# Edge-index pass plus a windowed one-hot-count layer-1 aggregation, with the general path kept behind a runtime branch

A Trainium2 kernel in raw Bass, reviewed for correctness before it was run.

## The reference

~~~python
import numpy as np
import jax
import jax.numpy as jnp
def _softmax(x, axis=-1):
    return jax.nn.softmax(x, axis=axis)
def _gelu(x):
    return jax.nn.gelu(x, approximate=True)
def _silu(x):
    return jax.nn.silu(x)
def _sigmoid(x):
    return jax.nn.sigmoid(x)
def _layernorm(x, axis=-1, eps=1e-05):
    m = jnp.mean(x, axis=axis, keepdims=True)
    v = jnp.var(x, axis=axis, keepdims=True)
    return (x - m) / jnp.sqrt(v + eps)
def _scatter_add(tgt, idx, src, axis=0):
    return tgt.at[idx].add(src)
def _segment_sum(src, seg, n):
    return jax.ops.segment_sum(src, seg, n)
kernel_name = 'mk_gnn_preln_d2_gnn_r8_e0a30c'
def setup_inputs(seed: int=0):
    np.random.seed(seed)
    _w = jnp.asarray
    def _rec_inputs():
        import jax
        import jax.numpy as jnp
        _gk = jax.random.key(seed)
        x = -0.0005121 + 1.001 * jax.random.normal(jax.random.fold_in(_gk, 1), (6250, 64), jnp.float32)
        _s = jax.random.randint(jax.random.fold_in(_gk, 2), (100000,), 0, 6250, jnp.int32)
        _d = jax.random.randint(jax.random.fold_in(_gk, 3), (100000,), 0, 6250, jnp.int32)
        _loop = jnp.arange(6250, dtype=jnp.int32)
        src = jnp.concatenate([_s, _d, _loop])
        dst = jnp.concatenate([_d, _s, _loop])
        _o = jnp.argsort(dst, stable=True)
        src = src[_o]
        dst = dst[_o]
        edge_attr3_2x64 = jax.random.uniform(jax.random.fold_in(_gk, 12), (206250, 2, 64), jnp.float32, 0.0, 1)
        return (x, src, dst, edge_attr3_2x64)
    x, src, dst, edge_attr3_2x64 = _rec_inputs()
    def _L0_gnn_setup():
        import jax, jax.numpy as jnp
        import numpy as np
        N_NODES = 6250
        N_EDGES = 100000
        IN_FEAT = 64
        OUT_FEAT = 64
        key = jax.random.key(seed)
        k_h, k_src, k_dst, k_w = jax.random.split(key, 4)
        h = jax.random.normal(k_h, (N_NODES, IN_FEAT), dtype=jnp.float32)
        src = jax.random.randint(k_src, (N_EDGES,), 0, N_NODES, dtype=jnp.int64)
        dst = jax.random.randint(k_dst, (N_EDGES,), 0, N_NODES, dtype=jnp.int64)
        W = jax.random.normal(k_w, (2 * IN_FEAT, OUT_FEAT), dtype=jnp.float32) * (1.0 / np.sqrt(2 * IN_FEAT))
        b = jnp.zeros((OUT_FEAT,), dtype=jnp.float32)
        return {'h': h, 'src': src, 'dst': dst, 'W': W, 'b': b}
    _L0_gnn_all = _L0_gnn_setup()
    _L0_gnn_in = {k: v for k, v in _L0_gnn_all.items() if k in ('W', 'b')}
    del _L0_gnn_all
    def _L1_gnn_setup():
        import jax, jax.numpy as jnp
        import numpy as np
        BETA = 0.2
        GAMMA = 0.95
        N_NODES = 12500
        N_EDGES = 200000
        D = 64
        key = jax.random.key(seed)
        k1, k2, k3, k4 = jax.random.split(key, 4)
        z = jax.random.normal(k1, (N_NODES, D), dtype=jnp.float32)
        e = jax.random.uniform(k2, (N_EDGES, 2, D), dtype=jnp.float32)
        src = jax.random.randint(k3, (N_EDGES,), 0, N_NODES, dtype=jnp.int64)
        dst = jax.random.randint(k4, (N_EDGES,), 0, N_NODES, dtype=jnp.int64)
        return {'z': z, 'e': e, 'src': src, 'dst': dst}
    _L1_gnn_all = _L1_gnn_setup()
    _L1_gnn_in = {k: v for k, v in _L1_gnn_all.items() if k in ()}
    del _L1_gnn_all
    return {'x': x, 'src': src, 'dst': dst, 'edge_attr3_2x64': edge_attr3_2x64, 'L0_gnn_W': _L0_gnn_in['W'], 'L0_gnn_b': _L0_gnn_in['b']}
def reference(x, src, dst, edge_attr3_2x64, L0_gnn_W, L0_gnn_b):
    import jax
    import jax.numpy as jnp
    def _L0_gnn_ref(h, src, dst, W, b):
        import jax, jax.numpy as jnp
        import numpy as np
        N_NODES = 6250
        N_EDGES = 100000
        IN_FEAT = 64
        OUT_FEAT = 64
        msgs = h[src]
        summed = jax.ops.segment_sum(msgs, dst, num_segments=N_NODES)
        deg = jax.ops.segment_sum(jnp.ones((src.shape[0],), h.dtype), dst, num_segments=N_NODES)
        h_N = summed / jnp.maximum(deg, 1.0)[:, None]
        h_total = jnp.concatenate([h, h_N], axis=1)
        return h_total @ W + b
    def _L1_gnn_ref(z, e, src, dst):
        import jax, jax.numpy as jnp
        import numpy as np
        BETA = 0.2
        GAMMA = 0.95
        N_NODES = 12500
        N_EDGES = 200000
        D = 64
        n = z.shape[0]
        zmax = jnp.max(z, axis=-1, keepdims=True)
        e0 = e[:, 0, :]
        e1 = e[:, 1, :]
        q = GAMMA * zmax[src] * e1 + e0
        sum_q = jax.ops.segment_sum(q, dst, num_segments=n)
        sum_ac = jax.ops.segment_sum(e1, dst, num_segments=n)
        z_new = BETA * z + (1.0 - BETA) * sum_q / (sum_ac + 1e-06)
        deg = jax.ops.segment_sum(jnp.ones(dst.shape, dtype=z.dtype), dst, num_segments=n)
        return jnp.where(deg[:, None] > 0, z_new, z)
    h = jnp.maximum(_layernorm(x, axis=-1), 0.0)
    x = x + _L0_gnn_ref(h, src, dst, L0_gnn_W, L0_gnn_b)
    h = jnp.maximum(_layernorm(x, axis=-1), 0.0)
    x = x + _L1_gnn_ref(h, edge_attr3_2x64, src, dst)
    return x
_drawn_inputs = setup_inputs
def setup_inputs(seed=0):
    import zlib
    import numpy as np
    out = dict(_drawn_inputs(seed))
    spreads = {'L0_gnn_b': (0.0, 0.1)}
    factors = {}
    for name, (base, spread) in spreads.items():
        noise = np.random.default_rng([zlib.crc32(name.encode()), seed]).standard_normal(out[name].shape)
        drawn = base * np.exp(spread * noise) if base else spread * noise
        out[name] = jnp.asarray(drawn.astype(out[name].dtype))
    for name, factor in factors.items():
        out[name] = (out[name] * factor).astype(out[name].dtype)
    return out
~~~

## The kernel before

This version passed the check below.

~~~python
from contextlib import ExitStack
import concourse.bass as bass
from concourse import mybir
from concourse.alu_op_type import AluOpType as ALU
ACT = mybir.ActivationFunctionType
AX = mybir.AxisListType
F32 = mybir.dt.float32
BF16 = mybir.dt.bfloat16
I32 = mybir.dt.int32
U32 = mybir.dt.uint32
P = 128
N = 6250
E = 206250
D = 64
F2 = 2 * D
T = (N + P - 1) // P
NP = T * P
TAIL = N - (T - 1) * P
H1 = D + 1
EPS = 1e-5
BETA = 0.2
GAMMA = 0.95
GC = 125
GN = E // GC
TG = 7
assert GC * GN == E and T % TG == 0
def layernorm_relu(nc, dve, act_done, dve_done, xin, hout, tmp, stat, n):
    steps = [n]
    def step(ins):
        steps[0] += 1
        ins.then_inc(dve_done, 1)
        dve.wait_ge(dve_done, steps[0])
    mean, ssq, rstd = stat[:, 0, :], stat[:, 1, :], stat[:, 3, :]
    step(nc.vector.reduce_sum(mean, xin, AX.X))
    step(nc.vector.tensor_scalar(mean, mean, 1.0 / D, None, ALU.mult))
    step(nc.vector.tensor_tensor(hout, xin, mean.unsqueeze(2).to_broadcast([P, T, D]), ALU.subtract))
    return step, ssq, rstd
def build(nc, x, src, dst, edge, W, b, out):
    ctx = ExitStack()
    with ctx:
        def sb(name, shape, dt=F32):
            return ctx.enter_context(nc.sbuf_tensor(name, shape, dt))
        def sem(name):
            return ctx.enter_context(nc.semaphore(name))
        mem = dict(
            xs=sb("xs", [P, T, D]), h=sb("h", [P, T, H1]), tmp=sb("tmp", [P, T, D]), stat=sb("stat", [P, 4, T]),
            ident=sb("ident", [P, P]), W=sb("W_sb", [P, D]), bias=sb("bias", [P, D]),
            sums=sb("sums", [P, T, F2]), z=sb("z", [P, T]), deg=sb("deg", [P, T]), eps=sb("eps", [P, 1]))
        for name, shape in (("h_dram", [NP, H1]), ("acc1_dram", [NP, H1]), ("z_dram", [NP, 1]), ("acc2_dram", [NP, F2])):
            mem[name] = nc.dram_tensor(name, shape, F32).ap()
        prepare(nc, ctx, sem, mem, x, W, b)
        general_sums(nc, ctx, sem, sb, mem, src, dst, edge, 1)
        update_nodes(nc, ctx, sem, sb, mem)
        general_sums(nc, ctx, sem, sb, mem, src, dst, edge, 2)
        write_result(nc, ctx, sem, sb, mem, out)
def prepare(nc, ctx, sem, m, x, W, b):
    tail_zero, x_in, w_in = sem("tail_zero"), sem("x_in"), sem("w_in")
    id_zero, id_done = sem("id_zero"), sem("id_done")
    xv = x[0:(T - 1) * P, :].rearrange("(t p) f -> p t f", p=P)
    ln_dve, ln_act = sem("ln1_dve"), sem("ln1_act")
    eps_set, ones_set = sem("eps_set"), sem("ones_set")
    with nc.Block() as block:
        @block.sync
        def _(sp):
            sp.dma_start(m["xs"][:, 0:T - 1, :], xv).then_inc(x_in, 16)
            sp.wait_ge(tail_zero, 1)
            sp.dma_start(m["xs"][0:TAIL, T - 1, :], x[(T - 1) * P:N, :]).then_inc(x_in, 16)
            sp.dma_start(m["W"][:], W).then_inc(w_in, 16)
            sp.dma_start(m["bias"][:], b.rearrange("(o f) -> o f", o=1).to_broadcast([P, D])).then_inc(w_in, 16)
            sp.wait_ge(w_in, 32)
        @block.gpsimd
        def _(pool):
            nc.gpsimd.memset(m["xs"][:, T - 1, :], 0.0).then_inc(tail_zero, 1)
            nc.gpsimd.memset(m["eps"][:], EPS).then_inc(eps_set, 1)
            nc.gpsimd.memset(m["h"][:, :, D:H1], 1.0).then_inc(ones_set, 1)
            nc.gpsimd.memset(m["ident"][:], 0.0).then_inc(id_zero, 1)
            pool.wait_ge(id_zero, 1)
            nc.gpsimd.affine_select(out=m["ident"][:], in_=m["ident"][:], compare_op=ALU.not_equal, fill=1.0,
                                    base=0, pattern=[[-1, P]], channel_multiplier=1).then_inc(id_done, 1)
        @block.vector
        def _(dve):
            dve.wait_ge(x_in, 32)
            normalize_dve(nc, dve, ln_dve, ln_act, m["xs"][:], m["h"][:, :, 0:D], m)
        @block.scalar
        def _(act):
            act.wait_ge(eps_set, 1)
            normalize_act(nc, act, ln_dve, ln_act, m["h"][:, :, 0:D], m)
def normalize_dve(nc, dve, ln_dve, ln_act, xin, hout, m):
    mean, ssq, std, rstd = (m["stat"][:, i, :] for i in range(4))
    nc.vector.reduce_sum(ssq, xin, AX.X).then_inc(ln_dve, 1)
    dve.wait_ge(ln_dve, 1)
    nc.vector.tensor_scalar(mean, ssq, 1.0 / D, None, ALU.mult).then_inc(ln_dve, 1)
    dve.wait_ge(ln_dve, 2)
    nc.vector.tensor_tensor(hout, xin, mean.unsqueeze(2).to_broadcast([P, T, D]), ALU.subtract).then_inc(ln_dve, 1)
    dve.wait_ge(ln_act, 1)
    nc.vector.reduce_sum(ssq, m["tmp"][:], AX.X).then_inc(ln_dve, 1)
    dve.wait_ge(ln_act, 2)
    nc.vector.reciprocal(rstd, std).then_inc(ln_dve, 1)
    dve.wait_ge(ln_dve, 5)
    nc.vector.scalar_tensor_tensor(out=hout, in0=hout, scalar=0.0, in1=rstd.unsqueeze(2).to_broadcast([P, T, D]),
                                   op0=ALU.max, op1=ALU.mult).then_inc(ln_dve, 1)
def normalize_act(nc, act, ln_dve, ln_act, hout, m):
    act.wait_ge(ln_dve, 3)
    nc.scalar.activation(m["tmp"][:], hout, ACT.Square).then_inc(ln_act, 1)
    act.wait_ge(ln_dve, 4)
    nc.scalar.activation(m["stat"][:, 2, :], m["stat"][:, 1, :], ACT.Sqrt, bias=m["eps"][:], scale=1.0 / D).then_inc(ln_act, 1)
def general_sums(nc, ctx, sem, sb, m, src, dst, edge, layer):
    R = H1 if layer == 1 else F2
    n = f"g{layer}_"
    acc = m["acc1_dram"] if layer == 1 else m["acc2_dram"]
    idx = sb(n + "idx", [GC, 2], I32)
    dstf = sb(n + "dstf", [GC, 1])
    same = sb(n + "same", [GC, GC])
    vals = sb(n + "vals", [GC, R])
    old = sb(n + "old", [GC, R])
    new = sb(n + "new", [GC, R])
    zero = sb(n + "zero", [P, R])
    zsrc = sb(n + "zsrc", [GC, 1])
    dst_row = ctx.enter_context(nc.psum_tensor(n + "dst_row", [GC, GC], F32))
    total = ctx.enter_context(nc.psum_tensor(n + "total", [GC, R], F32))
    names = ["zeroed", "table_out", "acc_zeroed", "acc_written", "idx_in", "edge_in", "rows_in", "dst_cast", "row_ready",
             "same_ready", "vals_ready", "scaled", "sum_ready", "new_ready", "sums_in",
             "gather_begun", "scatter_begun"]
    s = {k: sem(n + k) for k in names}
    srcv = src.rearrange("(c o) -> c o", o=1)
    dstv = dst.rearrange("(c o) -> c o", o=1)
    edgev = edge.rearrange("e a f -> e (a f)")
    per_chunk_loads = 32
    rows_per_chunk = 32
    with nc.Block() as block:
        @block.sync
        def _(sp):
            if layer == 1:
                sp.dma_start(m["h_dram"].rearrange("(t p) f -> p t f", p=P), m["h"][:]).then_inc(s["table_out"], 16)
            else:
                sp.dma_start(m["z_dram"].rearrange("(t p) o -> p t o", p=P), m["z"][:].unsqueeze(2), allow_slow_non_contiguous=True).then_inc(s["table_out"], 16)
            sp.wait_ge(s["zeroed"], 1)
            sp.dma_start(acc.rearrange("(t p) f -> p t f", p=P), zero[:].unsqueeze(1).to_broadcast([P, T, R])).then_inc(s["acc_zeroed"], 16)
            sp.wait_ge(s["acc_zeroed"], 16)
            sp.wait_ge(s["table_out"], 16)
            def load(i):
                sp.dma_start(idx[:, 0:1], srcv[bass.ds(i * GC, GC), :]).then_inc(s["idx_in"], 16)
                sp.dma_start(idx[:, 1:2], dstv[bass.ds(i * GC, GC), :]).then_inc(s["idx_in"], 16)
                if layer == 2:
                    sp.dma_start(vals[:], edgev[bass.ds(i * GC, GC), :]).then_inc(s["edge_in"], 16)
            load(0)
            with sp.Fori(1, GN) as i:
                sp.wait_ge(s["acc_written"], 16 * i)
                load(i)
            sp.wait_ge(s["acc_written"], 16 * GN)
            out = m["sums"][:, :, 0:R]
            sp.dma_start(out, acc.rearrange("(t p) f -> p t f", p=P)).then_inc(s["sums_in"], 16)
            sp.wait_ge(s["sums_in"], 16)
        @block.gpsimd
        def _(pool):
            nc.gpsimd.memset(zero[:], 0.0).then_inc(s["zeroed"], 1)
            with pool.Fori(0, GN) as i:
                pool.wait_ge(s["idx_in"], 32 * i + 32)
                pool.sem_inc(s["gather_begun"], 1)
                if layer == 1:
                    pool.indirect_dma_start(vals[:], None, m["h_dram"], bass.IndirectOffsetOnAxis(idx[:, 0:1].bitcast(U32), 0)).then_inc(s["rows_in"], 16)
                else:
                    pool.indirect_dma_start(zsrc[:], None, m["z_dram"], bass.IndirectOffsetOnAxis(idx[:, 0:1].bitcast(U32), 0)).then_inc(s["rows_in"], 16)
                pool.indirect_dma_start(old[:], None, acc, bass.IndirectOffsetOnAxis(idx[:, 1:2].bitcast(U32), 0)).then_inc(s["rows_in"], 16)
                pool.wait_ge(s["new_ready"], i + 1)
                pool.sem_inc(s["scatter_begun"], 1)
                pool.indirect_dma_start(acc, bass.IndirectOffsetOnAxis(idx[:, 1:2].bitcast(U32), 0), new[:], None).then_inc(s["acc_written"], 16)
        @block.vector
        def _(dve):
            with dve.Fori(0, GN) as i:
                dve.wait_ge(s["idx_in"], 32 * i + 32)
                nc.vector.tensor_copy(dstf[:], idx[:, 1:2]).then_inc(s["dst_cast"], 1)
                dve.wait_ge(s["row_ready"], i + 1)
                nc.vector.tensor_scalar(same[:], dst_row[:], dstf[:], None, ALU.is_equal).then_inc(s["same_ready"], 1)
                dve.wait_ge(s["rows_in"], 32 * i + 32)
                if layer == 2:
                    dve.wait_ge(s["edge_in"], 16 * i + 16)
                    nc.vector.scalar_tensor_tensor(out=vals[:, 0:D], in0=vals[:, D:F2], scalar=zsrc[:], in1=vals[:, 0:D],
                                                   op0=ALU.mult, op1=ALU.add).then_inc(s["vals_ready"], 1)
                dve.wait_ge(s["sum_ready"], i + 1)
                nc.vector.tensor_tensor(new[:], total[:], old[:], ALU.add).then_inc(s["new_ready"], 1)
        @block.tensor
        def _(pe):
            with pe.Fori(0, GN) as i:
                pe.wait_ge(s["dst_cast"], i + 1)
                nc.tensor.matmul(dst_row[:], dstf[:].to_broadcast([GC, GC]), m["ident"][0:GC, 0:GC], start=True, stop=True).then_inc(s["row_ready"], 1)
                pe.wait_ge(s["same_ready"], i + 1)
                if layer == 1:
                    pe.wait_ge(s["rows_in"], 32 * i + 32)
                else:
                    pe.wait_ge(s["vals_ready"], i + 1)
                nc.tensor.matmul(total[:], same[:], vals[:], start=True, stop=True).then_inc(s["sum_ready"], 1)
def update_nodes(nc, ctx, sem, sb, m):
    cat = sb("cat", [P, TG, F2])
    catT = sb("catT", [P, TG, P])
    rdeg = sb("rdeg", [P, T])
    psT = ctx.enter_context(nc.psum_tensor("psT", [P, 8, P], F32))
    psY = ctx.enter_context(nc.psum_tensor("psY", [P, 8, D], F32))
    deg_done, rdeg_done, bias_added, h_copied, n_scaled = (sem(k) for k in ("deg_done", "rdeg_done", "bias_added", "h_copied", "n_scaled"))
    turned, turned_out, projected, x_updated = (sem(k) for k in ("turned", "turned_out", "projected", "x_updated"))
    ln_dve, ln_act, z_max = sem("ln2_dve"), sem("ln2_act"), sem("z_max")
    with nc.Block() as block:
        @block.vector
        def _(dve):
            nc.vector.tensor_copy(m["deg"][:].unsqueeze(2), m["sums"][:, :, D:H1]).then_inc(deg_done, 1)
            dve.wait_ge(deg_done, 1)
            nc.vector.tensor_scalar(rdeg[:], m["deg"][:], 1.0, None, ALU.max).then_inc(rdeg_done, 1)
            dve.wait_ge(rdeg_done, 1)
            nc.vector.reciprocal(rdeg[:], rdeg[:]).then_inc(rdeg_done, 1)
            nc.vector.tensor_tensor(m["xs"][:], m["xs"][:], m["bias"][:].unsqueeze(1).to_broadcast([P, T, D]), ALU.add).then_inc(bias_added, 1)
            dve.wait_ge(rdeg_done, 2)
            nc.vector.tensor_tensor(m["sums"][:, :, 0:D], m["sums"][:, :, 0:D], rdeg[:].unsqueeze(2).to_broadcast([P, T, D]), ALU.mult).then_inc(n_scaled, 1)
            dve.wait_ge(bias_added, 1)
            dve.wait_ge(n_scaled, 1)
            with dve.Fori(0, T // TG) as g:
                nc.vector.tensor_copy(cat[:, :, 0:D], m["h"][:, bass.ds(g * TG, TG), 0:D]).then_inc(h_copied, 1)
                nc.vector.tensor_copy(cat[:, :, D:F2], m["sums"][:, bass.ds(g * TG, TG), 0:D]).then_inc(h_copied, 1)
                dve.wait_ge(projected, g + 1)
                xg = m["xs"][:, bass.ds(g * TG, TG), :]
                nc.vector.tensor_tensor(xg, xg, psY[:, 0:TG, :], ALU.add).then_inc(x_updated, 1)
            dve.wait_ge(x_updated, T // TG)
            normalize_dve(nc, dve, ln_dve, ln_act, m["xs"][:], m["h"][:, :, 0:D], m)
            dve.wait_ge(ln_dve, 6)
            nc.vector.tensor_reduce(m["z"][:], m["h"][:, :, 0:D], AX.X, ALU.max).then_inc(z_max, 1)
            dve.wait_ge(z_max, 1)
            nc.vector.tensor_scalar(m["z"][:], m["z"][:], GAMMA, None, ALU.mult).then_inc(z_max, 1)
        @block.tensor
        def _(pe):
            with pe.Fori(0, T // TG) as g:
                pe.wait_ge(h_copied, 2 * g + 2)
                for k in range(TG):
                    last = nc.tensor.transpose(psT[:, k, :], cat[:, k, :], m["ident"][:])
                last.then_inc(turned, 1)
                pe.wait_ge(turned_out, g + 1)
                for k in range(TG):
                    last = nc.tensor.matmul(psY[:, k, :], catT[:, k, :], m["W"][:], start=True, stop=True)
                last.then_inc(projected, 1)
        @block.scalar
        def _(act):
            with act.Fori(0, T // TG) as g:
                act.wait_ge(turned, g + 1)
                nc.scalar.copy(catT[:], psT[:, 0:TG, :]).then_inc(turned_out, 1)
            normalize_act(nc, act, ln_dve, ln_act, m["h"][:, :, 0:D], m)
def write_result(nc, ctx, sem, sb, m, out):
    coef = sb("coef", [P, T])
    den, coef_done, ratio, summed, stored = (sem(k) for k in ("den", "coef_done", "ratio", "summed", "stored"))
    q, ac = m["sums"][:, :, 0:D], m["sums"][:, :, D:F2]
    h = m["h"][:, :, 0:D]
    with nc.Block() as block:
        @block.vector
        def _(dve):
            nc.vector.tensor_scalar(ac, ac, 1e-6, None, ALU.add).then_inc(den, 1)
            nc.vector.tensor_scalar(coef[:], m["deg"][:], 0.0, BETA, ALU.is_equal, ALU.max).then_inc(coef_done, 1)
            dve.wait_ge(den, 1)
            nc.vector.reciprocal(ac, ac).then_inc(den, 1)
            dve.wait_ge(coef_done, 1)
            nc.vector.tensor_tensor(h, h, coef[:].unsqueeze(2).to_broadcast([P, T, D]), ALU.mult).then_inc(coef_done, 1)
            dve.wait_ge(den, 2)
            nc.vector.scalar_tensor_tensor(out=q, in0=q, scalar=1.0 - BETA, in1=ac, op0=ALU.mult, op1=ALU.mult).then_inc(ratio, 1)
            dve.wait_ge(coef_done, 2)
            nc.vector.tensor_tensor(h, h, m["xs"][:], ALU.add).then_inc(coef_done, 1)
            dve.wait_ge(ratio, 1)
            dve.wait_ge(coef_done, 3)
            nc.vector.tensor_tensor(m["tmp"][:], h, q, ALU.add).then_inc(summed, 1)
        @block.sync
        def _(sp):
            sp.wait_ge(summed, 1)
            sp.dma_start(out[0:(T - 1) * P, :].rearrange("(t p) f -> p t f", p=P), m["tmp"][:, 0:T - 1, :]).then_inc(stored, 16)
            sp.dma_start(out[(T - 1) * P:N, :], m["tmp"][0:TAIL, T - 1, :]).then_inc(stored, 16)
            sp.wait_ge(stored, 32)
_INS = ['x', 'src', 'dst', 'edge_attr3_2x64', 'L0_gnn_W', 'L0_gnn_b']
def kernel(**inputs):
    import numpy as _np
    import concourse.bacc as _bacc
    from concourse import mybir as _mybir
    from concourse.bass_utils import run_bass_kernel_spmd as _run
    nc = _bacc.Bacc("TRN2", target_bir_lowering=False, num_devices=1)
    arrays, args = {}, []
    for name in _INS:
        a = _np.ascontiguousarray(inputs[name])
        arrays[f"in_{name}_dram"] = a
        args.append(nc.dram_tensor(f"in_{name}_dram", a.shape, _mybir.dt.from_np(a.dtype), kind="ExternalInput").ap())
    out = nc.dram_tensor("out_0_dram", (N, D), F32, kind="ExternalOutput").ap()
    build(nc, *args, out)
    r = _run(nc, [arrays], core_ids=[0])
    return r.results[0]["out_0_dram"]
~~~

## The change

The change replaces the serial gather and scatter of layer 1, which takes 1650 dependent chunks, with dense matrix work. A new pass packs each edge's source and destination into a key, finds where every group of eight destinations starts in the sorted list, and tests that the list is sorted and no group exceeds 384 edges. When the test holds, each group's keys become one-hot matrices whose product counts edges per (source, destination), and these counts are multiplied by `h` to give neighbour sums and degrees. Otherwise the previous `general_sums` runs for layer 1.

~~~diff
--- before.py
+++ after.py
@@ -23,19 +23,28 @@
 GC = 125
 GN = E // GC
 TG = 7
 assert GC * GN == E and T % TG == 0
-def layernorm_relu(nc, dve, act_done, dve_done, xin, hout, tmp, stat, n):
-    steps = [n]
-    def step(ins):
-        steps[0] += 1
-        ins.then_inc(dve_done, 1)
-        dve.wait_ge(dve_done, steps[0])
-    mean, ssq, rstd = stat[:, 0, :], stat[:, 1, :], stat[:, 3, :]
-    step(nc.vector.reduce_sum(mean, xin, AX.X))
-    step(nc.vector.tensor_scalar(mean, mean, 1.0 / D, None, ALU.mult))
-    step(nc.vector.tensor_tensor(hout, xin, mean.unsqueeze(2).to_broadcast([P, T, D]), ALU.subtract))
-    return step, ssq, rstd
+WD = 8
+WT = P // WD
+WN = T * WT
+WV = 3
+WE = WV * P
+KW = T * WD
+KS = 512
+WS = 4
+OS = 2
+BS = 4
+WNP = 7 * P
+AR, AC = 110, 1875
+LR = 375
+LN = E // LR
+assert AR * AC == E and LN * LR == E and AC % LR == 0 and KW < KS and WN < WNP
+SK = 8
+SE = SK * P
+SN = (E + SE - 1) // SE
+SW = 64
+SO = SN * SE - E
 def build(nc, x, src, dst, edge, W, b, out):
     ctx = ExitStack()
     with ctx:
         def sb(name, shape, dt=F32):
@@ -47,10 +56,20 @@
             ident=sb("ident", [P, P]), W=sb("W_sb", [P, D]), bias=sb("bias", [P, D]),
             sums=sb("sums", [P, T, F2]), z=sb("z", [P, T]), deg=sb("deg", [P, T]), eps=sb("eps", [P, 1]))
         for name, shape in (("h_dram", [NP, H1]), ("acc1_dram", [NP, H1]), ("z_dram", [NP, 1]), ("acc2_dram", [NP, F2])):
             mem[name] = nc.dram_tensor(name, shape, F32).ap()
+        m = mem
+        m["key_dram"] = nc.dram_tensor("key_dram", [E, 2], F32).ap()
+        m["start_dram"] = nc.dram_tensor("start_dram", [WNP], F32).ap()
+        m["starts"] = sb("starts", [1, WNP], I32)
+        m["irregular"] = sb("irregular", [1, 1], I32)
         prepare(nc, ctx, sem, mem, x, W, b)
-        general_sums(nc, ctx, sem, sb, mem, src, dst, edge, 1)
+        index_edges(nc, sem, mem, src, dst)
+        irregular = nc.values_load(m["irregular"][0:1, 0:1], min_val=0, max_val=4 * P)
+        with nc.If(irregular > 0):
+            general_sums(nc, ctx, sem, sb, mem, src, dst, edge, 1)
+        with nc.Else():
+            window_sums(nc, sem, mem)
         update_nodes(nc, ctx, sem, sb, mem)
         general_sums(nc, ctx, sem, sb, mem, src, dst, edge, 2)
         write_result(nc, ctx, sem, sb, mem, out)
 def prepare(nc, ctx, sem, m, x, W, b):
@@ -189,8 +208,224 @@
                     pe.wait_ge(s["rows_in"], 32 * i + 32)
                 else:
                     pe.wait_ge(s["vals_ready"], i + 1)
                 nc.tensor.matmul(total[:], same[:], vals[:], start=True, stop=True).then_inc(s["sum_ready"], 1)
+def index_edges(nc, sem, m, src, dst):
+    ctx = ExitStack()
+    with ctx:
+        def sb(name, shape, dt=F32):
+            return ctx.enter_context(nc.sbuf_tensor(name, shape, dt))
+        srca, dsta = sb("srca", [AR, AC], I32), sb("dsta", [AR, AC], I32)
+        hi8, wid, low, part = (sb(k, [AR, AC], I32) for k in ("hi8", "wid", "low", "part"))
+        pairs = sb("pairs", [AR, AC, 2])
+        follow = sb("follow", [AR, 1], I32)
+        diff = sb("diff", [AR, AC])
+        bad = sb("bad", [P, 4])
+        badsum = sb("badsum", [P, 1])
+        ones = sb("ones_col", [P, 1])
+        lastrow = sb("lastrow", [AR, AC // LR])
+        w8 = sb("w8", [P, 7])
+        w8i = sb("w8i", [P, 7], I32)
+        junk = sb("junk", [P, LN])
+        row = sb("row", [P, 7])
+        rowi = sb("rowi", [P, 7], I32)
+        looked = sb("looked", [P, 7, LR], I32)
+        lookedf = sb("lookedf", [P, 7, LR])
+        within = sb("within", [P, 7])
+        start = sb("start", [P, 7])
+        srow = sb("srow", [1, WNP])
+        sdiff = sb("sdiff", [1, WNP])
+        ps_last = ctx.enter_context(nc.psum_tensor("ps_last", [P, 8, P], F32))
+        ps_bad = ctx.enter_context(nc.psum_tensor("ps_bad", [1, 1], F32))
+        idx_in, follow_in, key_out, start_out, start_in, row_in = (sem(k) for k in ("a_idx_in", "a_follow_in", "a_key_out", "a_start_out", "a_start_in", "a_row_in"))
+        memsets, w8_made, dve, act, last_spread, bad_total, ident_used = (sem(k) for k in ("a_memsets", "a_w8_made", "a_dve", "a_act", "a_last_spread", "a_bad_total", "a_ident"))
+        RC = AC // LR
+        with nc.Block() as block:
+            @block.sync
+            def _(sp):
+                sp.dma_start(dsta[:], dst.rearrange("(p c) -> p c", c=AC)).then_inc(idx_in, 16)
+                sp.wait_ge(memsets, 1)
+                sp.dma_start(follow[0:AR - 1, :], dst.rearrange("(p c) -> p c", c=AC)[1:AR, 0:1], allow_slow_non_contiguous=True).then_inc(follow_in, 16)
+                sp.dma_start(srca[:], src.rearrange("(p c) -> p c", c=AC)).then_inc(idx_in, 16)
+                sp.wait_ge(act, 2)
+                sp.dma_start(m["key_dram"].rearrange("(p c) a -> p (c a)", c=AC), pairs[:].rearrange("p c a -> p (c a)")).then_inc(key_out, 16)
+                sp.wait_ge(key_out, 16)
+            @block.gpsimd
+            def _(pool):
+                nc.gpsimd.memset(follow[:], 1 << 20).then_inc(memsets, 1)
+                nc.gpsimd.memset(ones[:], 1.0).then_inc(memsets, 1)
+                nc.gpsimd.memset(bad[:], 0.0).then_inc(memsets, 1)
+                nc.gpsimd.iota(w8i[:], [[P * WD, 7]], base=0, channel_multiplier=WD).then_inc(w8_made, 1)
+                pool.wait_ge(dve, 5)
+                for c in range(7):
+                    pool.indirect_dma_start(looked[:, c, :], None, dst.rearrange("(r c) -> r c", c=LR), bass.IndirectOffsetOnAxis(rowi[:, c:c + 1].bitcast(U32), 0)).then_inc(row_in, 16)
+                pool.wait_ge(row_in, 112)
+            @block.vector
+            def _(v):
+                v.wait_ge(idx_in, 16)
+                nc.vector.tensor_copy(lastrow[:], dsta[:].rearrange("p (r c) -> p r c", c=LR)[:, :, LR - 1]).then_inc(dve, 1)
+                v.wait_ge(w8_made, 1)
+                nc.vector.tensor_copy(w8[:], w8i[:]).then_inc(dve, 1)
+                v.wait_ge(dve, 2)
+                v.wait_ge(last_spread, 1)
+                for c in range(7):
+                    last = nc.vector.tensor_scalar(junk[:, 0:RC * AR].rearrange("p (r c) -> p r c", c=AR), ps_last[:, 0:RC, 0:AR], w8[:, c:c + 1], None, ALU.is_lt, ALU.add, accum_out=row[:, c:c + 1])
+                    if c == 6:
+                        last.then_inc(dve, 1)
+                v.wait_ge(dve, 3)
+                nc.vector.tensor_scalar(row[:], row[:], float(LN - 1), None, ALU.min).then_inc(dve, 1)
+                v.wait_ge(dve, 4)
+                nc.vector.tensor_copy(rowi[:], row[:]).then_inc(dve, 1)
+                v.wait_ge(idx_in, 32)
+                nc.vector.tensor_scalar(wid[:], dsta[:], 3, 9, ALU.logical_shift_right, ALU.logical_shift_left).then_inc(dve, 1)
+                nc.vector.tensor_scalar(hi8[:], srca[:], 7, 3, ALU.logical_shift_right, ALU.logical_shift_left).then_inc(dve, 1)
+                nc.vector.tensor_scalar(low[:], srca[:], P - 1, None, ALU.bitwise_and).then_inc(dve, 1)
+                v.wait_ge(dve, 6)
+                nc.vector.scalar_tensor_tensor(out=part[:], in0=dsta[:], scalar=WD - 1, in1=wid[:], op0=ALU.bitwise_and, op1=ALU.bitwise_or).then_inc(dve, 1)
+                v.wait_ge(dve, 9)
+                nc.vector.tensor_tensor(part[:], part[:], hi8[:], ALU.bitwise_or).then_inc(dve, 1)
+                nc.vector.tensor_tensor(diff[:, 0:AC - 1], dsta[:, 1:AC], dsta[:, 0:AC - 1], ALU.subtract).then_inc(dve, 1)
+                v.wait_ge(follow_in, 16)
+                nc.vector.tensor_tensor(diff[:, AC - 1:AC], follow[:], dsta[:, AC - 1:AC], ALU.subtract).then_inc(dve, 1)
+                v.wait_ge(dve, 12)
+                nc.vector.tensor_reduce(badsum[0:AR, :], diff[:], AX.X, ALU.min).then_inc(dve, 1)
+                v.wait_ge(dve, 13)
+                v.wait_ge(memsets, 3)
+                nc.vector.tensor_scalar(bad[0:AR, 0:1], badsum[0:AR, :], 0.0, None, ALU.is_lt).then_inc(dve, 1)
+                v.wait_ge(row_in, 112)
+                nc.vector.tensor_copy(lookedf[:], looked[:]).then_inc(dve, 1)
+                v.wait_ge(dve, 15)
+                for c in range(7):
+                    last = nc.vector.tensor_scalar(junk[:, 0:LR], lookedf[:, c, :], w8[:, c:c + 1], None, ALU.is_lt, ALU.add, accum_out=within[:, c:c + 1])
+                    if c == 6:
+                        last.then_inc(dve, 1)
+                v.wait_ge(dve, 16)
+                nc.vector.scalar_tensor_tensor(out=start[:], in0=row[:], scalar=float(LR), in1=within[:], op0=ALU.mult, op1=ALU.add).then_inc(dve, 1)
+                v.wait_ge(start_in, 16)
+                nc.vector.tensor_tensor(sdiff[:, 0:WN], srow[:, 1:WN + 1], srow[:, 0:WN], ALU.subtract).then_inc(dve, 1)
+                v.wait_ge(dve, 18)
+                nc.vector.tensor_reduce(sdiff[:, WN:WN + 1], sdiff[:, 0:WN], AX.X, ALU.max).then_inc(dve, 1)
+                v.wait_ge(dve, 19)
+                nc.vector.tensor_scalar(bad[0:1, 1:2], sdiff[:, WN:WN + 1], float(WE), None, ALU.is_gt).then_inc(dve, 1)
+                nc.vector.tensor_scalar(m["starts"][:], srow[:], float(E - WE), None, ALU.min).then_inc(dve, 1)
+                v.wait_ge(dve, 20)
+                nc.vector.reduce_sum(badsum[:], bad[:], AX.X).then_inc(dve, 1)
+                v.wait_ge(bad_total, 1)
+                nc.vector.tensor_copy(m["irregular"][:], ps_bad[:]).then_inc(dve, 1)
+            @block.tensor
+            def _(pe):
+                pe.wait_ge(dve, 1)
+                for r in range(RC):
+                    last = nc.tensor.matmul(ps_last[:, r, 0:AR], lastrow[:, r:r + 1].to_broadcast([AR, P]), m["ident"][0:AR, 0:AR], start=True, stop=True)
+                last.then_inc(last_spread, 1)
+                pe.wait_ge(dve, 22)
+                nc.tensor.matmul(ps_bad[:], badsum[:], ones[:], start=True, stop=True).then_inc(bad_total, 1)
+            @block.scalar
+            def _(a):
+                a.wait_ge(dve, 8)
+                nc.scalar.copy(pairs[:, :, 1], low[:]).then_inc(act, 1)
+                a.wait_ge(dve, 10)
+                nc.scalar.copy(pairs[:, :, 0], part[:]).then_inc(act, 1)
+                a.wait_ge(dve, 17)
+                a.dma_start(m["start_dram"].rearrange("(c p) -> p c", p=P), start[:], allow_slow_non_contiguous=True).then_inc(start_out, 16)
+                a.wait_ge(start_out, 16)
+                a.dma_start(srow[:], m["start_dram"].rearrange("(o c) -> o c", o=1)).then_inc(start_in, 16)
+def window_sums(nc, sem, m):
+    ctx = ExitStack()
+    with ctx:
+        def sb(name, shape, dt=F32):
+            return ctx.enter_context(nc.sbuf_tensor(name, shape, dt))
+        FP16 = mybir.dt.float16
+        iota_i = sb("iota_i", [P, KW], I32)
+        iota = sb("iota", [P, KW], FP16)
+        keys = sb("keys", [P, WS, WV, 2])
+        base = sb("base", [P, WT])
+        base_i = sb("base_i", [P, WT], I32)
+        hot_src = sb("hot_src", [P, OS, WV, P], BF16)
+        hot_key = sb("hot_key", [P, OS, WV, KW], BF16)
+        counts = sb("counts", [P, 2, T, P])
+        ps_counts = [ctx.enter_context(nc.psum_tensor(f"ps_counts{k}", [P, 512], F32)) for k in range(BS)]
+        ps_sums = [ctx.enter_context(nc.psum_tensor(f"ps_sums{k}", [P, 512], F32)) for k in range(2)]
+        iotas, iota_cast, base_set = sem("w_iotas"), sem("w_iota_cast"), sem("w_base_set")
+        keys_in = [sem(f"w_keys_in{k}") for k in range(WS)]
+        hots_made, counted, counts_out, summed, sums_out = (sem(k) for k in ("w_hots_made", "w_counted", "w_counts_out", "w_summed", "w_sums_out"))
+        with nc.Block() as block:
+            @block.sync
+            def _(sp):
+                sp.sem_inc(hots_made, WS)
+                with sp.Fori(0, WN, WS) as g:
+                    _, starts = nc.values_load_multi_w_load_instructions(
+                        m["starts"][0:1, bass.ds(g, WS)], engines=[mybir.EngineType.SP], min_val=0, max_val=E - WE,
+                        skip_runtime_bounds_check_because="the starts are clamped to this range when they are computed")
+                    for k in range(WS):
+                        sp.wait_ge(hots_made, g + k + 1)
+                        sp.dma_start(keys[:, k, :, :].rearrange("p j a -> p (j a)"),
+                                     m["key_dram"][bass.ds(starts[k], WE), :].rearrange("(p j) a -> p (j a)", j=WV)).then_inc(keys_in[k], 16)
+            @block.gpsimd
+            def _(pool):
+                nc.gpsimd.iota(iota_i[:], [[1, KW]], base=0, channel_multiplier=0).then_inc(iotas, 1)
+                nc.gpsimd.iota(base_i[:], [[KS, WT]], base=0, channel_multiplier=0).then_inc(iotas, 1)
+            @block.vector
+            def _(dve):
+                dve.sem_inc(counted, OS)
+                dve.wait_ge(iotas, 2)
+                nc.vector.tensor_copy(iota[:], iota_i[:]).then_inc(iota_cast, 1)
+                nc.vector.tensor_copy(base[:], base_i[:]).then_inc(base_set, 1)
+                dve.wait_ge(iota_cast, 1)
+                with dve.Fori(0, T) as t:
+                    dve.wait_ge(base_set, t + 1)
+                    for i in range(WT):
+                        k = i % WS
+                        dve.wait_ge(keys_in[k], t * (WT // WS * 16) + (i // WS + 1) * 16)
+                        dve.wait_ge(counted, t * WT + (i + 1))
+                        for j in range(WV):
+                            nc.vector.tensor_scalar(hot_src[:, i % OS, j, :], iota[:, 0:P], keys[:, k, j, 1:2], None, ALU.is_equal)
+                            last = nc.vector.tensor_scalar(hot_key[:, i % OS, j, :], iota[:], base[:, i:i + 1], keys[:, k, j, 0:1], ALU.add, ALU.is_equal)
+                        last.then_inc(hots_made, 1)
+                    dve.wait_ge(hots_made, t * WT + (WT + WS))
+                    nc.vector.tensor_scalar(base[:], base[:], float(WT * KS), None, ALU.add).then_inc(base_set, 1)
+            @block.tensor
+            def _(pe):
+                pe.sem_inc(counts_out, BS)
+                pe.sem_inc(sums_out, 2)
+                def product(t, half):
+                    pe.wait_ge(counts_out, t * WT + (WT + BS))
+                    pe.wait_ge(sums_out, t + 1)
+                    for c in range(T):
+                        last = nc.tensor.matmul(ps_sums[half][:, 0:H1], counts[:, half, c, :], m["h"][:, c, :], start=(c == 0), stop=(c == T - 1))
+                    last.then_inc(summed, 1)
+                def count(t, half, first=False):
+                    for i in range(WT):
+                        pe.wait_ge(hots_made, t * WT + (i + 1 + WS))
+                        pe.wait_ge(counts_out, t * WT + (i + 1))
+                        for j in range(WV):
+                            last = nc.tensor.matmul(ps_counts[i % BS][:, 0:KW], hot_src[:, i % OS, j, :], hot_key[:, i % OS, j, :], start=(j == 0), stop=(j == WV - 1))
+                        last.then_inc(counted, 1)
+                        if i == 1 and not first:
+                            product(t - 1, 1 - half)
+                count(0, 0, first=True)
+                with pe.Fori(1, T, 2) as t:
+                    count(t, 1)
+                    count(t + 1, 0)
+                product(T - 1, 0)
+            @block.scalar
+            def _(act):
+                act.sem_inc(summed, 2)
+                def sums_to_sbuf(t, half):
+                    act.wait_ge(summed, t + 3)
+                    nc.scalar.copy(m["sums"][:, bass.ds(t, 1), 0:H1], ps_sums[half][:, 0:H1].unsqueeze(1)).then_inc(sums_out, 1)
+                def counts_to_sbuf(t, half, first=False):
+                    act.wait_ge(summed, t + 1)
+                    for i in range(WT):
+                        act.wait_ge(counted, t * WT + (i + 1 + OS))
+                        nc.scalar.copy(counts[:, half, :, i * WD:(i + 1) * WD], ps_counts[i % BS][:, 0:KW].rearrange("p (c d) -> p c d", d=WD)).then_inc(counts_out, 1)
+                        if i == 1 and not first:
+                            sums_to_sbuf(t - 1, 1 - half)
+                counts_to_sbuf(0, 0, first=True)
+                with act.Fori(1, T, 2) as t:
+                    counts_to_sbuf(t, 1)
+                    counts_to_sbuf(t + 1, 0)
+                sums_to_sbuf(T - 1, 0)
 def update_nodes(nc, ctx, sem, sb, m):
     cat = sb("cat", [P, TG, F2])
     catT = sb("catT", [P, TG, P])
     rdeg = sb("rdeg", [P, T])
~~~

## The check

The check is the build for the chip, then a run in the instruction-level simulator with its race detector on. The run must end, and the outputs must be finite and agree with the reference within bounds. The ways it can end:

A. it passes
B. a data race: two accesses to the same memory (SBUF, PSUM or DRAM) that nothing orders, a PSUM bank conflict among them
C. a semaphore race: a wait that different increments can meet, or an increment or clear that is not ordered with a wait and can change what the wait sees
D. deadlock or hang: instructions wait on each other for ever, whether the build finds the cycle, the simulator stops, or the run times out
E. NaN or inf turns up in an output or on the way
F. wrong values: finite, but they differ from the reference by more than the check allows
G. a read of memory that was never written or still holds another tile's data, or an access out of bounds
H. the build refuses the kernel: no space, an operand or instruction that the hardware rules do not allow, or a check of the builder such as low-precision accumulation
I. the chip stops the program with an error

## The review, before the run

**Least trusted place: `idx_in` in `index_edges`.** SP issues the `dsta` load with `.then_inc(idx_in, 16)`. It then passes `sp.wait_ge(memsets, 1)`, issues the `follow` load, and issues the `srca` load with another `.then_inc(idx_in, 16)`. Nothing on SP waits for `dsta` to land in between.

The vector engine does `v.wait_ge(idx_in, 16)` and copies `lastrow` out of `dsta`. Up to 32 increments are then possible while 16 are required. The Trainium skill's DMA page says one queue does not complete in FIFO order, and that early per-engine completions of a later DMA can fill an earlier DMA's count. So the wait for 16 does not identify the `dsta` load. The later `v.wait_ge(idx_in, 32)` is sound but comes after the read.

Every older wait on a shared DMA semaphore asks for the whole total (`x_in` 32, `w_in` 32, `rows_in` 32 per trip). `edge_in`, `follow_in` and `keys_in[k]` are kept separate. This wait breaks that pattern. It stays safe only if the detector orders completions on one queue.

**Second doubt: `junk`.** Seven `tensor_scalar` instructions write it back to back, and only the seventh increments `dve`. This is a write-after-write on one in-order engine, and nobody reads `junk`. The `row` and `within` columns are disjoint, and the last completion covers them.

**`dve` counts.** The increments number 1 to 23. `rowi` is 5, `low` 8, the finished `part` 10, `within` 16, `start` 17, `badsum` 22. The waits in pool (5), scalar (8, 10, 17) and tensor (1, 22) match. Each same-engine read of a fresh result waits. `ones` reaches PE through `v.wait_ge(memsets, 3)` and `dve` 22.

**Index arithmetic.** `w8[p,c]` is 8(128c+p). `row` counts the 375-edge rows whose last destination is smaller, clamped to 549. `row*375+within` gives 206250 for windows past the end. Starts are clamped to E-384. The largest key is about 400263, below 2^24. Windows average 264 edges with a spread near 16, so 384 is not reached and the `Else` branch runs.

**Window pipeline, with w = 16t+i.**
- Keys: SP waits `hots_made >= w+1` with 4 credits, so slot w-4 is consumed. The DVE wait of 64t+16(i//4+1) equals 16(w//4+1). The next DMA on that slot is ordered after it.
- Hot slots: `counted >= w+1` with 2 credits means w-2 is multiplied.
- Count banks: `counts_out >= w+1` with 4 credits means w-4 is copied.
- `counts` halves: ACT waits `summed >= t+1` with 2 credits, so product t-2 is done.
- Sum banks: `sums_out >= t+1` means sums t-2 are copied.
- `product(t-1)` follows window 1 on PE, and `sums_to_sbuf(t-1)` sits at the same place on ACT. No cycle appears. `Fori(1, T, 2)` covers t=1..48, and the final product is 48.
- The initial `sem_inc` credits precede the other engine's first increment through the dependency chain.

**`base`.** It is updated only after all sixteen hot pairs complete, and it is guarded by `base_set`.

**Space.** SBUF peaks near 167 KB per partition. If PSUM allocations take whole banks, two kept from `general_sums` plus six fill exactly eight. The older `psT` after two small tensors suggests some alignment. About 85 named semaphores are used.

**Initialisation and numerics.** `sums[:, :, 0:65]` is written for all 49 tiles, and later columns are not read before layer 2. Padding sources have count zero against finite `h`. One-hots are exact in BF16, `iota` up to 391 is exact in FP16, and counts and products are fp32.

**Builder risks.** These are `nc.Else()`, `accum_out` with `op1=ALU.add`, and `scalar_tensor_tensor` with an integer bitwise immediate. Nothing in the earlier version exercises them.

Chances: A 29%, B 9%, C 45%, D 2%, E 1%, F 5%, G 2%, H 6%, I 1%.

Forecast: C.

## The result

The version failed with a semaphore race.

~~~text
SemaphoreRace: DVE (I-146) waits for semaphore $109 a_idx_in >= 16, which can be met by SP (I-107) (incremented it to 16) and also by SP (I-110) (incremented it to 32): on hardware the wait may pass after either.
~~~

## The repair

A later version passed the same check. Against the failing version:

~~~diff
--- before.py
+++ after.py
@@ -225,7 +225,7 @@
         lastrow = sb("lastrow", [AR, AC // LR])
         w8 = sb("w8", [P, 7])
         w8i = sb("w8i", [P, 7], I32)
-        junk = sb("junk", [P, LN])
+        junk = sb("junk", [P, 7, LN], BF16)
         row = sb("row", [P, 7])
         rowi = sb("rowi", [P, 7], I32)
         looked = sb("looked", [P, 7, LR], I32)
@@ -236,7 +236,7 @@
         sdiff = sb("sdiff", [1, WNP])
         ps_last = ctx.enter_context(nc.psum_tensor("ps_last", [P, 8, P], F32))
         ps_bad = ctx.enter_context(nc.psum_tensor("ps_bad", [1, 1], F32))
-        idx_in, follow_in, key_out, start_out, start_in, row_in = (sem(k) for k in ("a_idx_in", "a_follow_in", "a_key_out", "a_start_out", "a_start_in", "a_row_in"))
+        idx_in, src_in, follow_in, key_out, start_out, start_in, row_in = (sem(k) for k in ("a_idx_in", "a_src_in", "a_follow_in", "a_key_out", "a_start_out", "a_start_in", "a_row_in"))
         memsets, w8_made, dve, act, last_spread, bad_total, ident_used = (sem(k) for k in ("a_memsets", "a_w8_made", "a_dve", "a_act", "a_last_spread", "a_bad_total", "a_ident"))
         RC = AC // LR
         with nc.Block() as block:
@@ -245,7 +245,7 @@
                 sp.dma_start(dsta[:], dst.rearrange("(p c) -> p c", c=AC)).then_inc(idx_in, 16)
                 sp.wait_ge(memsets, 1)
                 sp.dma_start(follow[0:AR - 1, :], dst.rearrange("(p c) -> p c", c=AC)[1:AR, 0:1], allow_slow_non_contiguous=True).then_inc(follow_in, 16)
-                sp.dma_start(srca[:], src.rearrange("(p c) -> p c", c=AC)).then_inc(idx_in, 16)
+                sp.dma_start(srca[:], src.rearrange("(p c) -> p c", c=AC)).then_inc(src_in, 16)
                 sp.wait_ge(act, 2)
                 sp.dma_start(m["key_dram"].rearrange("(p c) a -> p (c a)", c=AC), pairs[:].rearrange("p c a -> p (c a)")).then_inc(key_out, 16)
                 sp.wait_ge(key_out, 16)
@@ -268,14 +268,14 @@
                 v.wait_ge(dve, 2)
                 v.wait_ge(last_spread, 1)
                 for c in range(7):
-                    last = nc.vector.tensor_scalar(junk[:, 0:RC * AR].rearrange("p (r c) -> p r c", c=AR), ps_last[:, 0:RC, 0:AR], w8[:, c:c + 1], None, ALU.is_lt, ALU.add, accum_out=row[:, c:c + 1])
+                    last = nc.vector.tensor_scalar(junk[:, c, 0:RC * AR].rearrange("p (r c) -> p r c", c=AR), ps_last[:, 0:RC, 0:AR], w8[:, c:c + 1], None, ALU.is_lt, ALU.add, accum_out=row[:, c:c + 1])
                     if c == 6:
                         last.then_inc(dve, 1)
                 v.wait_ge(dve, 3)
                 nc.vector.tensor_scalar(row[:], row[:], float(LN - 1), None, ALU.min).then_inc(dve, 1)
                 v.wait_ge(dve, 4)
                 nc.vector.tensor_copy(rowi[:], row[:]).then_inc(dve, 1)
-                v.wait_ge(idx_in, 32)
+                v.wait_ge(src_in, 16)
                 nc.vector.tensor_scalar(wid[:], dsta[:], 3, 9, ALU.logical_shift_right, ALU.logical_shift_left).then_inc(dve, 1)
                 nc.vector.tensor_scalar(hi8[:], srca[:], 7, 3, ALU.logical_shift_right, ALU.logical_shift_left).then_inc(dve, 1)
                 nc.vector.tensor_scalar(low[:], srca[:], P - 1, None, ALU.bitwise_and).then_inc(dve, 1)
@@ -295,7 +295,7 @@
                 nc.vector.tensor_copy(lookedf[:], looked[:]).then_inc(dve, 1)
                 v.wait_ge(dve, 15)
                 for c in range(7):
-                    last = nc.vector.tensor_scalar(junk[:, 0:LR], lookedf[:, c, :], w8[:, c:c + 1], None, ALU.is_lt, ALU.add, accum_out=within[:, c:c + 1])
+                    last = nc.vector.tensor_scalar(junk[:, c, 0:LR], lookedf[:, c, :], w8[:, c:c + 1], None, ALU.is_lt, ALU.add, accum_out=within[:, c:c + 1])
                     if c == 6:
                         last.then_inc(dve, 1)
                 v.wait_ge(dve, 16)
~~~

## Which parts matter

Each of these was run through the same check:

- only the part of the repair at lines 228 to 228 (from `junk = sb("junk", [P, LN])`) of the failing version: was refused by the build ("IndexError: slice (Some(0), Some(550), None) for dimension 1 is out of range [0, 7] for [128, 7, 550] /   line 519, in kernel: build(nc, *args, out) /   line 66, in build: index_edges(nc, sem, mem, src, dst)")
- only the part of the repair at lines 271 to 271 (from `last = nc.vector.tensor_scalar(junk[:, 0:RC * AR].rearrange("p (r c) -`) of the failing version: was refused by the build ("IndexError: too many indices for AP: access pattern is 2-dimensional, but 3 were indexed /   line 519, in kernel: build(nc, *args, out) /   line 66, in build: index_edges(nc, sem, mem, src, dst)")
- only the part of the repair at lines 298 to 298 (from `last = nc.vector.tensor_scalar(junk[:, 0:LR], lookedf[:, c, :], w8[:, `) of the failing version: was refused by the build ("IndexError: too many indices for AP: access pattern is 2-dimensional, but 3 were indexed /   line 519, in kernel: build(nc, *args, out) /   line 66, in build: index_edges(nc, sem, mem, src, dst)")
- the repair without its part at lines 228 to 228 (from `junk = sb("junk", [P, LN])`) of the failing version: was refused by the build ("IndexError: too many indices for AP: access pattern is 2-dimensional, but 3 were indexed /   line 519, in kernel: build(nc, *args, out) /   line 66, in build: index_edges(nc, sem, mem, src, dst)")
- the repair without its part at lines 271 to 271 (from `last = nc.vector.tensor_scalar(junk[:, 0:RC * AR].rearrange("p (r c) -`) of the failing version: was refused by the build ("IndexError: slice (Some(0), Some(550), None) for dimension 1 is out of range [0, 7] for [128, 7, 550] /   line 519, in kernel: build(nc, *args, out) /   line 66, in build: index_edges(nc, sem, mem, src, dst)")
- the repair without its part at lines 278 to 278 (from `v.wait_ge(idx_in, 32)`) of the failing version: deadlocked ("DeadlockException: Deadlock detected! / simulate(): machine quiescent with 19 timeline(s) still parked — deadlock: /   core 0 I-112: parked on SemWait { wait: SyncWait { sync_type: semaphore, id: 119, ant_name: Some("a_act"), wait_mode: sem_ge_imm, wait_value: Some(2), wait_reg: None }, receive_overhead_ns: 0 }")

## Why

The fault lies in three lines of `index_edges`. SP issues the destination load first:

`sp.dma_start(dsta[:], dst.rearrange("(p c) -> p c", c=AC)).then_inc(idx_in, 16)`

It then waits for `memsets`, issues the `follow` load on `follow_in`, and issues the source load on the same semaphore as the first:

`sp.dma_start(srca[:], src.rearrange("(p c) -> p c", c=AC)).then_inc(idx_in, 16)`

`sp.wait_ge(memsets, 1)` is met by a GpSimd memset and says nothing about `dsta`. Both loads can therefore be in flight together, and `idx_in` can rise to 32.

The vector engine's first wait is `v.wait_ge(idx_in, 16)`, after which it copies `lastrow` out of `dsta`. The wait is meant for the `dsta` load, but the value 16 names no particular DMA. The message says this: `a_idx_in >= 16` "can be met by SP (I-107) (incremented it to 16) and also by SP (I-110) (incremented it to 32)". Of the two increments on `idx_in` in code order, the first is the `dsta` load and the second the `srca` load.

The second wait, `v.wait_ge(idx_in, 32)`, asks for the whole total, so it is sound. It comes after `lastrow` has already been read and cannot protect that read.

Three lines of the repair remove the fault:
- The declaration adds `src_in`.
- The `srca` load ends in `.then_inc(src_in, 16)`.
- The later wait becomes `v.wait_ge(src_in, 16)`.

Now only the `dsta` load raises `idx_in`, so 16 means that `dsta` has landed. The later reads of `dsta` on the vector engine follow that same wait in program order. This cures the ordering and does not merely silence the check.

The run without line 278 shows that the wait must move with the increment. In code order, `v.wait_ge(idx_in, 32)` stands before the three instructions that take `dve` to 8. ACT's first copy waits for `dve` 8. SP's `sp.wait_ge(act, 2)` follows the `srca` load and waits for both ACT copies. With `src_in` taking the second increment, `idx_in` stops at 16 and the vector wait is never met. ACT never copies, and SP stays parked on `a_act` at 2, as the tool reports for I-112.

The three `junk` lines have no part in this message. They make `junk` BF16 and give each of the seven `tensor_scalar` instructions of a loop its own row, where the failing version had all seven write the same columns with no wait between them. Their five partial runs were refused for index errors, because the new shape and the new indexing need each other. Those runs show nothing about the race.

No run has the `junk` lines left out together, which would leave the three `src_in` lines alone. The evidence does not settle whether the `junk` overlap would have been reported next. The part of the repair aimed at the reported fault is the three `src_in` lines. A smaller change would be to raise the first wait to `v.wait_ge(idx_in, 32)`, at the cost of holding `lastrow` back for the `srca` load. Neither was run.

## On a chip

Yes, it can do harm. The Trainium skill's DMA page reports that two in-flight DMAs sharing one semaphore let an early wait pass on trn2 while parts of the first transfer were still stale; here that would put stale values in `lastrow`, and through `row` and `rowi` into the window starts. If both sides carry 110 as their slowest dimension, that page's rule gives 11 engines per load with 5 increments posted at once, so six engine completions out of 22 could meet the wait; this is worked from the page and was not measured on this kernel.

## The review in hindsight

The forecast was right. The deciding step was to compare the wait with what could be outstanding: "Up to 32 increments are then possible while 16 are required", together with the check that `sp.wait_ge(memsets, 1)` does not wait for `dsta`. Setting it beside the older waits, which ask for the whole total, showed that this one breaks the kernel's own pattern.

The review left open whether the detector orders completions on one queue. For these two loads the run answers that it does not accept that order.

One closure was not tested by the runs. The review treated the `junk` overlap as harmless because it is "a write-after-write on one in-order engine, and nobody reads `junk`". The repair gives each write its own row, and no run shows whether that was needed, so this remains open.

The places it found safe in `window_sums` are unchanged in the version that passed.

## What to carry to other kernels

When several DMAs that can be in flight together raise one semaphore, a wait on it identifies a transfer only if it asks for all of them. Where a wait asks for less, give that transfer a semaphore of its own or ask for the whole total, even when one engine issues all the loads in order. Look for this where a change inserts an early consumer of the first of several loads. When an increment is moved to another semaphore, move every wait that counted it: the run without the changed wait deadlocked.
